# A change to a kernel

A Trainium2 kernel in raw Bass. Each change is traced through the code before it is run; then its result is given, and at the end why.

## The inputs

From the reference program:

~~~python
kernel_name = 'mk_adj_resnorm_d4_adj_r2_f84c0d'
~~~

The reference program's inputs, by name, type and shape:

~~~text
x: float32 [4096, 128]
adj: float32 [4096, 4096]
L0_gnn_w_global: float32 [1]
L0_gnn_w_local: float32 [4096]
L0_gnn_W_agg: float32 [128, 128]
L1_gnn_H_v: float32 [128, 1]
L2_gnn_W1: float32 [128, 16]
L2_gnn_W2: float32 [16, 128, 128]
L2_gnn_b: float32 [16, 128]
L3_gnn_W: float32 [128, 128]
L3_gnn_b: float32 [128]
~~~

## The kernel

This version passes the check below. Parts that the changes do not touch are left out, as marked.

~~~python
from contextlib import ExitStack
import concourse.bass as bass
from concourse import mybir
F32 = mybir.dt.float32
F32R = mybir.dt.float32r
BF16 = mybir.dt.bfloat16
ALU = mybir.AluOpType
ACT = mybir.ActivationFunctionType
P = 128
N = 4096
D = 128
TILES = N // P
GT = 4
GN = GT * P
GROUPS = N // GN
SLOT = 2048
RING = 8
PN = 2 * P
CHUNKS = RING
K = 16
EPS = 1e-5
BIG = 2.0 ** 80
def build(nc, x, adj_rows, adj_cols, w_global, w_local, w_agg, h_v, w1, w2, b2, w3t, b3, out):
    with ExitStack() as ctx:
        def sb(name, shape, dt=F32):
            return ctx.enter_context(nc.sbuf_tensor(name, shape, dt))
        def sem(name):
            return ctx.enter_context(nc.semaphore(name))
        KB = 1024
        arena = nc.sbuf_usable_end // 32 * 32 - 176 * KB
        def place(name, at_kb, shape, dt=F32):
            return nc.alloc_sbuf_tensor_at(name, shape, dt, offset=arena + at_kb * KB)
        XA = place("XA", 0, [P, TILES * D])
        XB = place("XB", 16, [P, TILES * D])
        SG = place("SG", 32, [P, TILES * D])
        h_hi = place("h_hi", 16, [P, TILES * D], F32R)
        h_lo = place("h_lo", 32, [P, TILES * D], F32R)
        ring = place("ring", 48, [P, RING, SLOT])
        eT = place("eT", 112, [P, 2, TILES, PN])
        a_hi = place("a_hi", 112, [P, 2, SLOT], F32R)
        a_lo = place("a_lo", 128, [P, 2, SLOT], F32R)
        w2_hi = place("w2_hi", 112, [D, K * D], F32R)
        w2_lo = place("w2_lo", 120, [D, K * D], F32R)
        terms = place("terms", 128, [P, K, D])
        s_hi = place("s_hi", 144, [P, TILES * D], F32R)
        s_lo = place("s_lo", 160, [P, TILES * D], F32R)
        w2_sb = sb("w2_sb", [P, K * D])
        penalty = w2_sb[:, :].bitcast(BF16)
        acc_sb = sb("acc_sb", [P, 4, GN])
        y = sb("y", [P, GT, D])
        xn = sb("xn", [P, GT, D])
        xT_sb = sb("xT_sb", [P, GN])
        tT_hi = sb("tT_hi", [P, P], F32R)
        tT_lo = sb("tT_lo", [P, P], F32R)
        ident = sb("ident", [P, P])
        wagg_sb = sb("wagg_sb", [D, D])
        w3t_sb = sb("w3t_sb", [D, D])
        w1_sb = sb("w1_sb", [D, K])
        w1_hi = sb("w1_hi", [D, K], F32R)
        w1_lo = sb("w1_lo", [D, K], F32R)
# ... lines 61 to 77 left out
        node_all = sb("node_all", [P, TILES * K])
        node_cur = sb("node_cur", [P, K])
        node4 = sb("node4", [P, GT * K])
        nodeT_sb = sb("nodeT_sb", [K, GN])
        acc = ctx.enter_context(nc.psum_tensor("acc", [P, 4, GN], F32))
        turn = ctx.enter_context(nc.psum_tensor("turn", [P, 2, GN], F32))
        nat = ctx.enter_context(nc.psum_tensor("nat", [P, GN], F32))
        xT = ctx.enter_context(nc.psum_tensor("xT", [P, GN], F32))
        nodeps = xT[:, 256:256 + K]
        landed = [sem(f"landed{i}") for i in range(RING)]
        x_landed = [sem(f"x_landed{i}") for i in range(CHUNKS)]
        small_landed = sem("small_landed")
        w2_landed = sem("w2_landed")
        stored = sem("stored")
        hi_done = sem("hi_done")
        lo_done = sem("lo_done")
        slot_used = sem("slot_used")
        x_hi_done = sem("x_hi_done")
        x_lo_done = sem("x_lo_done")
        ident_zero = sem("ident_zero")
# ... lines 98 to 103 left out
        acc_saved = sem("acc_saved")
        nat_done = sem("nat_done")
        nat_read = sem("nat_read")
# ... lines 107 to 133 left out
        p_xT = sem("p_xT")
        p_hi = sem("p_hi")
        p_lo = sem("p_lo")
        p_node = sem("p_node")
        p_node_saved = sem("p_node_saved")
        p_hw = sem("p_hw")
        p_hw_read = sem("p_hw_read")
        mix_done = sem("mix_done")
        mix_hi = sem("mix_hi")
        mix_lo = sem("mix_lo")
        node4_done = sem("node4_done")
        nodeT_done = sem("nodeT_done")
        nodeT_saved = sem("nodeT_saved")
        CUT2, CUT3 = 64, 96
        USED2, USED2B, USED3 = 64, 96, 128
        def cols(buf, start, width):
            return buf[:, start:start + width] if isinstance(start, int) else buf[:, bass.ds(start, width)]
        def tile(buf, t):
            return cols(buf, t * D, D)
        def group(buf, g):
            return cols(buf, g * GN, GN)
        def bank_of(b):
            return acc[:, b, :] if isinstance(b, int) else acc[:, bass.ds(b, 1), :].rearrange("p o n -> p (o n)")
# ... lines 157 to 160 left out
        def _(sp):
            def load(c, src, n, after=None, value=None):
                if after is not None:
                    sp.wait_ge(after, value)
                sp.dma_start(ring[:, c, :].rearrange("p (a n) -> p a n", a=src.shape[1]), src).then_inc(landed[c], 16)
            def columns(g, c):
                if isinstance(g, int):
                    return adj_cols[g:g + 1, :, c * SLOT:(c + 1) * SLOT].rearrange("o p n -> p o n")
                return adj_cols[bass.ds(g, 1), :, c * SLOT:(c + 1) * SLOT].rearrange("o p n -> p o n")
            def wide(t):
                part = slice(t * GN, (t + 1) * GN) if isinstance(t, int) else bass.ds(t * GN, GN)
                return adj_cols[0:4, :, part].rearrange("g p n -> p g n")
            def rows(t, half):
                return adj_rows[bass.ds(t, 1), :, half * SLOT:(half + 1) * SLOT].rearrange("o p n -> p o n")
            for c in range(CHUNKS):
                sp.dma_start(group(XA, c), group(x, c)).then_inc(x_landed[c], 16)
                load(c, columns(0, c), 0)
            with sp.Fori(1, GROUPS) as g:
                for c in range(CHUNKS):
                    load(c, columns(g, c), g, lo_done, g * RING + (c + 1 - RING))
            for c in range(CHUNKS):
                load(c, rows(c // 2, c % 2), GROUPS, lo_done, GROUPS * RING + (c + 1 - RING))
            with sp.Fori(1, GROUPS) as g:
                for c in range(CHUNKS):
                    load(c, rows(g * GT + c // 2, c % 2), g + GROUPS, turned, (g - 1) * (GT * CHUNKS) + 4 * (c + 1))
# ... lines 186 to 188 left out
                load(c, wide(c), 16, turned, (GROUPS - 1) * (GT * CHUNKS) + 4 * (c + 1))
            with sp.Fori(1, 4) as m:
                for c in range(CHUNKS):
                    load(c, wide(m * CHUNKS + c), m + 16, slot_used, (m - 1) * RING + (USED2 + c + 1))
            for c in range(CHUNKS):
                load(c, columns(4, c), 20, slot_used, 3 * RING + (USED2 + c + 1))
            with sp.Fori(5, GROUPS) as g:
                for c in range(CHUNKS):
                    load(c, columns(g, c), g + 16, lo_done, (g - 5) * RING + (CUT2 + c + 1))
            with sp.Fori(0, 4) as m:
                for c in range(CHUNKS):
                    load(c, wide(m * CHUNKS + c), m + 24, lo_done, m * RING + (CUT3 - RING + c + 1))
            with sp.Fori(4, GROUPS) as g:
                for c in range(CHUNKS):
                    load(c, columns(g, c), g + 24, lo_done, g * RING + (CUT3 - RING + c + 1))
            with sp.Fori(0, GROUPS) as g:
                sp.wait_ge(x_done, g + (3 * GROUPS + 1))
                sp.dma_start(out[bass.ds(g, 1), :, :, :].rearrange("o t p d -> p (o t) d"),
# ... lines 207 to 209 left out
        def _(pool):
            pool.memset(ident[:, :], 0.0).then_inc(ident_zero, 1)
            pool.memset(minus_half[:, :], -0.5).then_inc(consts, 1)
            pool.memset(ones_row[:, :], 1.0).then_inc(consts, 1)
            pool.wait_ge(ident_zero, 1)
            pool.affine_select(out=ident[:, :], in_=ident[:, :], compare_op=ALU.not_equal, fill=1.0, base=0,
                               pattern=[[-1, P]], channel_multiplier=1).then_inc(consts, 1)
            pool.wait_ge(consts, 3)
            with pool.Fori(0, 4 * GROUPS) as e:
                pool.wait_ge(var_done, e + 1)
                pool.tensor_tensor(rstd[:, :], var4[:, :], minus_half[:, :], ALU.pow).then_inc(rstd_done, 1)
        @block.scalar
        def _(act):
            for dst, src in ((wagg_sb[:, :], w_agg), (gate[:, 0:TILES], w_local), (gate[:, TILES:TILES + 1], w_global),
                             (hv_sb[:, :], h_v), (w1_sb[:, :], w1), (b2_sb[:, :], b2), (w3t_sb[:, :], w3t),
                             (b3_sb[:, :], b3)):
                act.dma_start(dst, src).then_inc(small_landed, 16)
            def high(c, rounds, free, b):
                act.wait_ge(landed[c], rounds * 16)
                if free is not None:
                    act.wait_ge(slot_used, free)
                act.activation(a_hi[:, b, :], ring[:, c, :], ACT.Copy).then_inc(hi_done, 1)
            def save_acc(complete, value, bank, k=0, turned_back=None):
                act.wait_ge(complete, value)
                if turned_back is not None:
                    act.wait_ge(nat_done, turned_back)
                act.activation(acc_sb[:, k, :], bank, ACT.Copy).then_inc(acc_saved, 1)
# ... lines 237 to 244 left out
            def save_scores(g):
                act.wait_ge(small_done, g + 1)
                act.activation(group(SG, g), turn[:, 0, :], ACT.Copy, scale=1.0 / BIG).then_inc(small_saved, 1)
            for c in range(CHUNKS):
                act.wait_ge(x_landed[c], 16)
                act.activation(group(s_hi, c), group(XA, c), ACT.Copy).then_inc(x_hi_done, 1)
                high(c, 1, c - 1 if c >= 2 else None, c % 2)
            act.wait_ge(small_landed, 16 * 8)
            act.activation(gate[:, :], gate[:, :], ACT.Exp, scale=-1.0).then_inc(gate_exp, 1)
            act.activation(w1_hi[:, :], w1_sb[:, :], ACT.Copy).then_inc(w1_hi_done, 1)
            def layer0(g):
                first = isinstance(g, int)
                for c in range(CHUNKS):
                    high(c, g + 1, g * RING + (c - 1), c % 2)
                    if c == 1:
                        save_acc(slot_used, g * RING, bank_of(0 if first else (g - 1) % 4),
                                 turned_back=None if first else g - 1)
                        if not first:
                            save_scores(g - 2)
                    if c == 6:
                        keep_xn(g - 1, group(XB, g - 1))
                    if c == 7:
                        save_xT(g - 1, first=first)
            layer0(1)
            with act.Fori(2, GROUPS) as g:
                layer0(g)
            last = GROUPS - 1
            save_acc(slot_used, GROUPS * RING, bank_of(last % 4), turned_back=last)
            save_scores(last - 1)
            save_xT(last)
            save_scores(last)
# ... lines 276 to 301 left out
            act.wait_ge(w2_landed, 16)
            act.wait_ge(weighed, 2 * GROUPS - 1)
            act.activation(w2_hi[:, :], w2_sb[:, :], ACT.Copy).then_inc(w2_hi_done, 1)
            def tile_high(t):
                act.wait_ge(p_xT, t + 1)
                if not (isinstance(t, int) and t == 0):
                    act.wait_ge(p_hw, t * 4)
                act.activation(tT_hi[:, :], xT[:, 0:P], ACT.Copy).then_inc(p_hi, 1)
            def mixture_high(t):
                act.wait_ge(mix_done, t + 1)
                act.activation(tile(s_hi, t), tile(SG, t), ACT.Copy).then_inc(mix_hi, 1)
            tile_high(0)
            save_acc(weighed, 2 * GROUPS, acc[:, 3, :], turned_back=2 * GROUPS - 1)
            with act.Fori(1, TILES) as t:
                tile_high(t)
                mixture_high(t - 1)
            mixture_high(TILES - 1)
            def node_in(g, first=False):
                if not first:
                    act.wait_ge(nodeT_done, g)
                act.activation(node4[:, :], cols(node_all, g * (GT * K), GT * K), ACT.Copy).then_inc(node4_done, 1)
            def node_turned(g):
                act.wait_ge(nodeT_done, g + 1)
                act.wait_ge(nat_done, g + 2 * GROUPS)
                act.activation(nodeT_sb[:, :], xT[0:K, :], ACT.Copy).then_inc(nodeT_saved, 1)
            def h_high(g):
                act.wait_ge(small_done, g + (GROUPS + 1))
                act.activation(group(h_hi, g), turn[:, 0, :], ACT.Copy).then_inc(small_saved, 1)
            def layer2(g):
                first = isinstance(g, int)
                for c in range(CHUNKS):
                    free = None if first and c < 2 else (g - 4) * RING + (USED2B + c - 1)
                    high(c, g + 17, free, c % 2)
                    if c == 0:
                        node_in(g - 4, first=first)
                    if c == 1:
                        save_acc(slot_used, USED2B, bank_of(g - 4), turned_back=g - 4 + 2 * GROUPS)
                        node_turned(g - 4)
                        if not first:
                            h_high(g - 5)
                    if c == 6:
                        keep_xn(g - 4 + 2 * GROUPS, group(XA, g - 4))
                    if c == 7:
                        save_xT(g - 4 + GROUPS)
# ... lines 346 to 348 left out
                layer2(g)
            act.wait_ge(nat_done, 2 * GROUPS + 4)
            for k in range(3):
                save_acc(slot_used, USED2B + (k + 1) * RING, acc[:, k, :], k)
            for t in range(2 * RING):
                high(t % RING, 25 + t // RING, USED3 + t - 1, t % 2)
                k = 4 + t // 4
                if t == 1:
                    save_acc(slot_used, USED3, acc[:, 3, :], 3)
                if t % 4 == 0:
                    h_high(k - 1)
                    node_in(k)
# ... lines 361 to 365 left out
            h_high(7)
            with act.Fori(2, 4) as m:
                for c in range(CHUNKS):
                    high(c, m + 25, m * RING + (USED3 + c - 1), c % 2)
            with act.Fori(4, GROUPS - 1) as g:
                for c in range(CHUNKS):
                    high(c, g + 25, g * RING + (USED3 + c - 1), c % 2)
                    if c in (1, 4):
                        e = (g - 4) * 2 + c // 4
                        save_acc(slot_used, g * RING + USED3, bank_of(e % 4), c // 4, turned_back=e + (3 * GROUPS - 1))
            for c in range(CHUNKS):
                high(c, GROUPS - 1 + 25, (GROUPS - 1) * RING + (USED3 + c - 1), c % 2)
                if c == 1:
                    save_acc(slot_used, USED3 + 7 * RING, acc[:, 2, :], 2)
            save_acc(slot_used, USED3 + 8 * RING, acc[:, 3, :], 3)
        @block.tensor
        def _(pe):
            pe.wait_ge(consts, 3)
            def three(dst, x_hi, x_lo, m_hi, m_lo, start, stop):
                pe.matmul(dst, x_hi, m_hi, start=start, stop=False)
                pe.matmul(dst, x_hi, m_lo, start=False, stop=False)
                return pe.matmul(dst, x_lo, m_hi, start=False, stop=stop)
            def group_chunk(cut, c, hi, lo, bank):
                pe.wait_ge(lo_done, cut)
                for a in range(4):
                    t = 4 * c + a
                    mm = three(bank, tile(hi, t), tile(lo, t), a_hi[:, c % 2, a * GN:(a + 1) * GN],
                               a_lo[:, c % 2, a * GN:(a + 1) * GN], t == 0, t == TILES - 1)
                mm.then_inc(slot_used, 1)
            def turn_back(e, k, weight, extra=False):
                pe.wait_ge(acc_saved, e + 1)
                if not (isinstance(e, int) and e == 0):
                    pe.wait_ge(nat_read, e)
                for q in range(GT):
                    mm = pe.matmul(nat[:, q * D:(q + 1) * D], acc_sb[:, k, q * P:(q + 1) * P], weight[:, :],
                                   start=True, stop=not extra)
                    if extra:
                        mm = pe.matmul(nat[:, q * D:(q + 1) * D], nodeT_sb[:, q * P:(q + 1) * P], b2_sb[:, :],
                                       start=False, stop=True)
                mm.then_inc(nat_done, 1)
# ... lines 406 to 414 left out
                pe.matmul(turn[:, 0, :], hv_wide[:, :], xT_sb[:, :], start=True, stop=True).then_inc(small_done, 1)
            for c in range(CHUNKS):
                pe.wait_ge(x_lo_done, c + 1)
                group_chunk(c + 1, c, s_hi, s_lo, acc[:, 0, :])
            pe.wait_ge(small_landed, 16 * 8)
            pe.wait_ge(hv_ready, 1)
            def layer0(g, four_ago=True):
                if four_ago:
                    pe.wait_ge(acc_saved, g - 3)
                for c in range(CHUNKS):
                    group_chunk(g * RING + (c + 1), c, s_hi, s_lo, bank_of(g % 4))
                    if c == 1:
                        turn_back(g - 1, 0, wagg_sb)
                    if c == 6:
                        turn_x(g - 1)
                    if c == 7:
                        scores(g - 1)
# ... lines 432 to 474 left out
            def turn_tile(t):
                if t >= TILES - GT:
                    pe.wait_ge(x_done, 2 * GROUPS)
                elif t == 0:
                    pe.wait_ge(x_done, 2 * GROUPS - 2)
                elif t == TILES - 2 * GT:
                    pe.wait_ge(x_done, 2 * GROUPS - 1)
                if t >= 1:
                    pe.wait_ge(p_lo, t)
                pe.transpose(xT[:, 0:P], tile(XA, t), ident[:, :]).then_inc(p_xT, 1)
            def node(t):
                pe.wait_ge(p_lo, t + 1)
                if t >= 1:
                    pe.wait_ge(p_node_saved, t)
                three(nodeps, tT_hi[:, :], tT_lo[:, :], w1_hi[:, :], w1_lo[:, :], True, True).then_inc(p_node, 1)
            def bases(t, c):
                n = 4 * t + c
                if n >= 2:
                    pe.wait_ge(p_hw_read, n - 1)
                part = slice(c * GN, (c + 1) * GN)
                three(turn[:, c % 2, :], tT_hi[:, :], tT_lo[:, :], w2_hi[:, part], w2_lo[:, part],
                      True, True).then_inc(p_hw, 1)
            turn_tile(0)
            weigh(GROUPS - 1, 1, range(TILES), acc[:, 3, :])
            pe.wait_ge(w1_cut, 1)
            pe.wait_ge(w2_cut, 1)
            for t in range(2):
                if t:
                    turn_tile(t)
                node(t)
                for c in range(4):
                    bases(t, c)
            turn_back(2 * GROUPS - 1, 0, ident)
            pe.wait_ge(acc_saved, 2 * GROUPS)
            for t in range(TILES):
                if t + 2 < TILES:
                    turn_tile(t + 2)
                pe.wait_ge(landed[t % RING], 16 * (2 * GROUPS + t // RING + 1))
                pe.wait_ge(mix_done, t + 1)
                for k in range(4):
                    mm = pe.matmul(acc[:, k, :], tile(SG, t), ring[:, t % RING, k * GN:(k + 1) * GN],
                                   start=(t == 0), stop=(t == TILES - 1))
                    if k == 3:
                        mm.then_inc(slot_used, 1)
                    if t + 2 < TILES:
                        if k == 0:
                            node(t + 2)
# ... lines 522 to 539 left out
            def layer2(g):
                for c in range(CHUNKS):
                    if c == 0:
                        turn_node(g - 4)
                        pe.wait_ge(acc_saved, g + (2 * GROUPS - 3))
                    group_chunk((g - 4) * RING + (CUT2 + c + 1), c, s_hi, s_lo, bank_of(g - 4))
                    if c == 1:
                        pe.wait_ge(nodeT_saved, g - 3)
                        turn_back(g + (2 * GROUPS - 4), 0, ident, extra=True)
                    if c == 6:
                        turn_x(g + (2 * GROUPS - 4))
                    if c == 7:
                        project(g - 4)
# ... lines 553 to 557 left out
            for t in range(TILES):
# ... lines 559 to 568 left out
                        turn_x(k + 2 * GROUPS)
                if t % 4 == 0:
                    pe.wait_ge(h_lo_done, t // GT + 1)
                pe.wait_ge(lo_done, CUT3 + t + 1)
                for a, (st, mv_) in enumerate(((h_hi, a_hi), (h_hi, a_lo), (h_lo, a_hi))):
                    for b in range(4):
                        mm = pe.matmul(acc[:, b, :], tile(st, t), mv_[:, t % 2, b * GN:(b + 1) * GN],
                                       start=(t == 0 and a == 0), stop=(t == TILES - 1 and a == 2))
                mm.then_inc(slot_used, 1)
            with pe.Fori(4, GROUPS - 1) as g:
                for c in range(CHUNKS):
                    if c == 0:
                        pe.wait_ge(acc_saved, (g - 4) * 2 + (3 * GROUPS + 1))
                    group_chunk(g * RING + (CUT3 + c + 1), c, h_hi, h_lo, bank_of(g - 4))
                    if c in (2, 5):
                        turn_back((g - 4) * 2 + (3 * GROUPS + c // 4), c // 4, ident)
            for c in range(CHUNKS):
                group_chunk((GROUPS - 1) * RING + (CUT3 + c + 1), c, h_hi, h_lo, acc[:, 3, :])
                if c == 2:
                    turn_back(3 * GROUPS + 6, 2, ident)
            turn_back(3 * GROUPS + 7, 3, ident)
        @block.vector
        def _(dve):
            flat_y = y[:, :, :].rearrange("p t d -> p (t d)")
            def low(c, cut, b):
                dve.wait_ge(hi_done, cut)
                dve.tensor_tensor(a_lo[:, b, :], ring[:, c, :], a_hi[:, b, :].bitcast(F32),
                                  ALU.subtract).then_inc(lo_done, 1)
            def norm_stats(e):
                for q in range(GT):
                    bn = dve.bn_stats(stats[:, q, :], y[:, q, :])
# ... lines 600 to 618 left out
            for c in range(CHUNKS):
                dve.wait_ge(x_hi_done, c + 1)
                dve.tensor_tensor(group(s_lo, c), group(XA, c), group(s_hi, c).bitcast(F32),
                                  ALU.subtract).then_inc(x_lo_done, 1)
                low(c, c + 1, c % 2)
            dve.wait_ge(small_landed, 16 * 8)
            dve.tensor_copy(hv_wide[:, :], hv_sb[:, 0:1].to_broadcast([D, P])).then_inc(hv_ready, 1)
            dve.wait_ge(w1_hi_done, 1)
# ... lines 627 to 651 left out
            def layer0(g):
                first = isinstance(g, int)
                for c in range(CHUNKS):
                    low(c, g * RING + (c + 1), c % 2)
                    if c == 2:
                        residual0(g - 1)
                    if c == 3:
                        stats0(g - 1)
                    if c == 4:
                        norm_var(g - 1)
                    if c == 5:
                        if not first:
                            dve.wait_ge(xn_kept, g - 1)
                        norm_out(g - 1, in_xn)
# ... lines 666 to 733 left out
            inverse(GROUPS - 1)
            dve.wait_ge(w2_hi_done, 1)
            dve.tensor_tensor(w2_lo[:, :], w2_sb[:, :], w2_hi[:, :].bitcast(F32), ALU.subtract).then_inc(w2_cut, 1)
            def tile_low(t):
                dve.wait_ge(p_hi, t + 1)
                dve.tensor_tensor(tT_lo[:, :], xT[:, 0:P], tT_hi[:, :].bitcast(F32), ALU.subtract).then_inc(p_lo, 1)
            def mixture(t):
                dve.wait_ge(p_node, t + 1)
                dve.tensor_copy(node_cur[:, :], nodeps)
                dve.tensor_copy(cols(node_all, t * K, K), nodeps).then_inc(p_node_saved, 1)
                dve.wait_ge(p_node_saved, t + 1)
                for c in range(4):
                    dve.wait_ge(p_hw, t * 4 + (c + 1))
                    dve.tensor_tensor(terms[:, 4 * c:4 * c + 4, :],
                                      turn[:, c % 2, :].rearrange("p (k f) -> p k f", k=4),
                                      node_cur[:, 4 * c:4 * c + 4].rearrange("p (k o) -> p k o", o=1).to_broadcast([P, 4, D]),
                                      ALU.mult).then_inc(p_hw_read, 1)
                dve.wait_ge(p_hw_read, t * 4 + 4)
                dve.tensor_reduce(tile(SG, t), terms[:, :, :].rearrange("p k f -> p f k"),
                                  mybir.AxisListType.X, ALU.add).then_inc(mix_done, 1)
            def mixture_low(t):
                dve.wait_ge(mix_hi, t + 1)
                dve.tensor_tensor(tile(s_lo, t), tile(SG, t), tile(s_hi, t).bitcast(F32),
                                  ALU.subtract).then_inc(mix_lo, 1)
            tile_low(0)
            mixture(0)
            tile_low(1)
            mixture(1)
            mixture_low(0)
            finish1(GROUPS - 1)
            with dve.Fori(2, TILES) as t:
                tile_low(t)
                mixture(t)
                mixture_low(t - 1)
            mixture_low(TILES - 1)
            def residual2(g):
                e = g + 2 * GROUPS
# ... lines 771 to 774 left out
            def h_low(g):
                dve.wait_ge(small_saved, g + (GROUPS + 1))
                dve.tensor_tensor(group(h_lo, g), turn[:, 0, :], group(h_hi, g).bitcast(F32),
                                  ALU.subtract).then_inc(h_lo_done, 1)
# ... lines 779 to 782 left out
            def layer2(g):
                first = isinstance(g, int)
                for c in range(CHUNKS):
                    low(c, (g - 4) * RING + (CUT2 + c + 1), c % 2)
                    if c == 1 and not first:
                        h_low(g - 5)
                    if c == 2:
                        residual2(g - 4)
                    if c == 3:
                        dve.wait_ge(nat_read, g + (2 * GROUPS - 3))
                        norm_stats(g + (2 * GROUPS - 4))
                    if c == 4:
                        norm_var(g + (2 * GROUPS - 4))
                    if c == 5:
                        out2(g - 4)
            layer2(4)
            with dve.Fori(5, GROUPS) as g:
                layer2(g)
            for t in range(2 * RING):
                low(t % RING, CUT3 + t + 1, t % 2)
                k = 4 + t // 4
                if t % 4 == 0:
                    h_low(k - 1)
# ... lines 806 to 812 left out
            h_low(7)
            with dve.Fori(2, 4) as m:
                for c in range(CHUNKS):
                    low(c, m * RING + (CUT3 + c + 1), c % 2)
            def residual3(g):
                e = g + 3 * GROUPS
                dve.wait_ge(x_done, e)
# ... lines 820 to 824 left out
            dve.wait_ge(xn_kept, 2 * GROUPS)
            def layer3(g, epilogues):
                for c in range(CHUNKS):
                    low(c, g * RING + (CUT3 + c + 1), c % 2)
                    if c >= 2 and (c - 2) // 3 < len(epilogues):
                        e = epilogues[(c - 2) // 3]
                        if c in (2, 5):
# ... lines 832 to 844 left out
_OUT = (GROUPS, GT, P, D)
def kernel(**inputs):
# ... lines 847 to 867 left out
    for name, value in laid.items():
        value = np.ascontiguousarray(value)
        arrays[f"in_{name}"] = value
        args.append(nc.dram_tensor(f"in_{name}", value.shape, mybir.dt.from_np(value.dtype), kind="ExternalInput").ap())
    args.append(nc.dram_tensor("out", _OUT, F32, kind="ExternalOutput").ap())
# ... lines 873 to 876 left out
~~~

## The check

Each version is built for the chip and then run in the instruction-level simulator with its race detector on. The run must end, and the outputs must be finite and agree with the reference within bounds. A version can fail by a data race, a semaphore race, a deadlock, NaN or inf, wrong values, a read of memory that it has not written, or a refusal by the build. The simulator fills memory that was never written with NaN and refuses most reads of bytes that still belong to an earlier tile.

## Change 1, to the kernel above

~~~diff
--- before.py
+++ after.py
@@ -16,6 +16,8 @@
 SLOT = 2048
 RING = 8
 PN = 2 * P
+CUT = SLOT // 2
+ROUND = 2 * RING
 CHUNKS = RING
 K = 16
 EPS = 1e-5
@@ -37,8 +39,8 @@
         h_lo = place("h_lo", 32, [P, TILES * D], F32R)
         ring = place("ring", 48, [P, RING, SLOT])
         eT = place("eT", 112, [P, 2, TILES, PN])
-        a_hi = place("a_hi", 112, [P, 2, SLOT], F32R)
-        a_lo = place("a_lo", 128, [P, 2, SLOT], F32R)
+        a_hi = place("a_hi", 112, [P, 4, CUT], F32R)
+        a_lo = place("a_lo", 128, [P, 4, CUT], F32R)
         w2_hi = place("w2_hi", 112, [D, K * D], F32R)
         w2_lo = place("w2_lo", 120, [D, K * D], F32R)
         terms = place("terms", 128, [P, K, D])
@@ -50,8 +52,8 @@
         y = sb("y", [P, GT, D])
         xn = sb("xn", [P, GT, D])
         xT_sb = sb("xT_sb", [P, GN])
-        tT_hi = sb("tT_hi", [P, P], F32R)
-        tT_lo = sb("tT_lo", [P, P], F32R)
+        tT_hi = sb("tT_hi", [P, 2, P], F32R)
+        tT_lo = sb("tT_lo", [P, 2, P], F32R)
         ident = sb("ident", [P, P])
         wagg_sb = sb("wagg_sb", [D, D])
         w3t_sb = sb("w3t_sb", [D, D])
@@ -78,12 +80,13 @@
         node_all = sb("node_all", [P, TILES * K])
         node_cur = sb("node_cur", [P, K])
         node4 = sb("node4", [P, GT * K])
-        nodeT_sb = sb("nodeT_sb", [K, GN])
+        nodeT_sb = w2_sb[0:K, 0:GN]
+        assert nc.sbuf_base <= arena
         acc = ctx.enter_context(nc.psum_tensor("acc", [P, 4, GN], F32))
         turn = ctx.enter_context(nc.psum_tensor("turn", [P, 2, GN], F32))
         nat = ctx.enter_context(nc.psum_tensor("nat", [P, GN], F32))
         xT = ctx.enter_context(nc.psum_tensor("xT", [P, GN], F32))
-        nodeps = xT[:, 256:256 + K]
+        nodeps = nat[:, 0:K]
         landed = [sem(f"landed{i}") for i in range(RING)]
         x_landed = [sem(f"x_landed{i}") for i in range(CHUNKS)]
         small_landed = sem("small_landed")
@@ -91,7 +94,7 @@
         stored = sem("stored")
         hi_done = sem("hi_done")
         lo_done = sem("lo_done")
-        slot_used = sem("slot_used")
+        used = sem("used")
         x_hi_done = sem("x_hi_done")
         x_lo_done = sem("x_lo_done")
         ident_zero = sem("ident_zero")
@@ -144,8 +147,11 @@
         node4_done = sem("node4_done")
         nodeT_done = sem("nodeT_done")
         nodeT_saved = sem("nodeT_saved")
-        CUT2, CUT3 = 64, 96
-        USED2, USED2B, USED3 = 64, 96, 128
+        CUT2 = GROUPS * ROUND
+        CUT3 = CUT2 + 4 * ROUND
+        USED2 = CUT2
+        USED2B = USED2 + TILES
+        USED3 = USED2B + 4 * ROUND
         def cols(buf, start, width):
             return buf[:, start:start + width] if isinstance(start, int) else buf[:, bass.ds(start, width)]
         def tile(buf, t):
@@ -177,9 +183,9 @@
                 load(c, columns(0, c), 0)
             with sp.Fori(1, GROUPS) as g:
                 for c in range(CHUNKS):
-                    load(c, columns(g, c), g, lo_done, g * RING + (c + 1 - RING))
+                    load(c, columns(g, c), g, lo_done, g * ROUND + (2 * (c + 1) - ROUND))
             for c in range(CHUNKS):
-                load(c, rows(c // 2, c % 2), GROUPS, lo_done, GROUPS * RING + (c + 1 - RING))
+                load(c, rows(c // 2, c % 2), GROUPS, lo_done, (GROUPS - 1) * ROUND + 2 * (c + 1))
             with sp.Fori(1, GROUPS) as g:
                 for c in range(CHUNKS):
                     load(c, rows(g * GT + c // 2, c % 2), g + GROUPS, turned, (g - 1) * (GT * CHUNKS) + 4 * (c + 1))
@@ -189,18 +195,18 @@
                 load(c, wide(c), 16, turned, (GROUPS - 1) * (GT * CHUNKS) + 4 * (c + 1))
             with sp.Fori(1, 4) as m:
                 for c in range(CHUNKS):
-                    load(c, wide(m * CHUNKS + c), m + 16, slot_used, (m - 1) * RING + (USED2 + c + 1))
+                    load(c, wide(m * CHUNKS + c), m + 16, used, (m - 1) * RING + (USED2 + c + 1))
             for c in range(CHUNKS):
-                load(c, columns(4, c), 20, slot_used, 3 * RING + (USED2 + c + 1))
+                load(c, columns(4, c), 20, used, 3 * RING + (USED2 + c + 1))
             with sp.Fori(5, GROUPS) as g:
                 for c in range(CHUNKS):
-                    load(c, columns(g, c), g + 16, lo_done, (g - 5) * RING + (CUT2 + c + 1))
+                    load(c, columns(g, c), g + 16, lo_done, (g - 5) * ROUND + (CUT2 + 2 * (c + 1)))
             with sp.Fori(0, 4) as m:
                 for c in range(CHUNKS):
-                    load(c, wide(m * CHUNKS + c), m + 24, lo_done, m * RING + (CUT3 - RING + c + 1))
+                    load(c, wide(m * CHUNKS + c), m + 24, lo_done, m * ROUND + (CUT3 - ROUND + 2 * (c + 1)))
             with sp.Fori(4, GROUPS) as g:
                 for c in range(CHUNKS):
-                    load(c, columns(g, c), g + 24, lo_done, g * RING + (CUT3 - RING + c + 1))
+                    load(c, columns(g, c), g + 24, lo_done, g * ROUND + (CUT3 - ROUND + 2 * (c + 1)))
             with sp.Fori(0, GROUPS) as g:
                 sp.wait_ge(x_done, g + (3 * GROUPS + 1))
                 sp.dma_start(out[bass.ds(g, 1), :, :, :].rearrange("o t p d -> p (o t) d"),
@@ -224,11 +230,13 @@
                              (hv_sb[:, :], h_v), (w1_sb[:, :], w1), (b2_sb[:, :], b2), (w3t_sb[:, :], w3t),
                              (b3_sb[:, :], b3)):
                 act.dma_start(dst, src).then_inc(small_landed, 16)
-            def high(c, rounds, free, b):
+            def high(c, rounds, before):
                 act.wait_ge(landed[c], rounds * 16)
-                if free is not None:
-                    act.wait_ge(slot_used, free)
-                act.activation(a_hi[:, b, :], ring[:, c, :], ACT.Copy).then_inc(hi_done, 1)
+                for h in range(2):
+                    if before is not None and not (isinstance(before, int) and before + h < 4):
+                        act.wait_ge(used, before + (h - 3))
+                    act.activation(a_hi[:, (2 * c + h) % 4, :], ring[:, c, h * CUT:(h + 1) * CUT],
+                                   ACT.Copy).then_inc(hi_done, 1)
             def save_acc(complete, value, bank, k=0, turned_back=None):
                 act.wait_ge(complete, value)
                 if turned_back is not None:
@@ -248,16 +256,16 @@
             for c in range(CHUNKS):
                 act.wait_ge(x_landed[c], 16)
                 act.activation(group(s_hi, c), group(XA, c), ACT.Copy).then_inc(x_hi_done, 1)
-                high(c, 1, c - 1 if c >= 2 else None, c % 2)
+                high(c, 1, 2 * c)
             act.wait_ge(small_landed, 16 * 8)
             act.activation(gate[:, :], gate[:, :], ACT.Exp, scale=-1.0).then_inc(gate_exp, 1)
             act.activation(w1_hi[:, :], w1_sb[:, :], ACT.Copy).then_inc(w1_hi_done, 1)
             def layer0(g):
                 first = isinstance(g, int)
                 for c in range(CHUNKS):
-                    high(c, g + 1, g * RING + (c - 1), c % 2)
+                    high(c, g + 1, g * ROUND + 2 * c)
                     if c == 1:
-                        save_acc(slot_used, g * RING, bank_of(0 if first else (g - 1) % 4),
+                        save_acc(used, g * ROUND, bank_of(0 if first else (g - 1) % 4),
                                  turned_back=None if first else g - 1)
                         if not first:
                             save_scores(g - 2)
@@ -269,7 +277,7 @@
             with act.Fori(2, GROUPS) as g:
                 layer0(g)
             last = GROUPS - 1
-            save_acc(slot_used, GROUPS * RING, bank_of(last % 4), turned_back=last)
+            save_acc(used, GROUPS * ROUND, bank_of(last % 4), turned_back=last)
             save_scores(last - 1)
             save_xT(last)
             save_scores(last)
@@ -302,19 +310,22 @@
             act.wait_ge(w2_landed, 16)
             act.wait_ge(weighed, 2 * GROUPS - 1)
             act.activation(w2_hi[:, :], w2_sb[:, :], ACT.Copy).then_inc(w2_hi_done, 1)
-            def tile_high(t):
+            def tile_high(t, b):
                 act.wait_ge(p_xT, t + 1)
-                if not (isinstance(t, int) and t == 0):
-                    act.wait_ge(p_hw, t * 4)
-                act.activation(tT_hi[:, :], xT[:, 0:P], ACT.Copy).then_inc(p_hi, 1)
+                if not (isinstance(t, int) and t < 2):
+                    act.wait_ge(p_hw, t * 4 - 4)
+                act.activation(tT_hi[:, b, :], xT[:, 0:P], ACT.Copy).then_inc(p_hi, 1)
             def mixture_high(t):
                 act.wait_ge(mix_done, t + 1)
                 act.activation(tile(s_hi, t), tile(SG, t), ACT.Copy).then_inc(mix_hi, 1)
-            tile_high(0)
+            tile_high(0, 0)
+            tile_high(1, 1)
             save_acc(weighed, 2 * GROUPS, acc[:, 3, :], turned_back=2 * GROUPS - 1)
-            with act.Fori(1, TILES) as t:
-                tile_high(t)
-                mixture_high(t - 1)
+            with act.Fori(1, TILES // 2) as u:
+                for b in range(2):
+                    tile_high(u * 2 + b, b)
+                    mixture_high(u * 2 + (b - 2))
+            mixture_high(TILES - 2)
             mixture_high(TILES - 1)
             def node_in(g, first=False):
                 if not first:
@@ -330,12 +341,11 @@
             def layer2(g):
                 first = isinstance(g, int)
                 for c in range(CHUNKS):
-                    free = None if first and c < 2 else (g - 4) * RING + (USED2B + c - 1)
-                    high(c, g + 17, free, c % 2)
+                    high(c, g + 17, None if first and c < 2 else (g - 4) * ROUND + (USED2B + 2 * c))
                     if c == 0:
                         node_in(g - 4, first=first)
                     if c == 1:
-                        save_acc(slot_used, USED2B, bank_of(g - 4), turned_back=g - 4 + 2 * GROUPS)
+                        save_acc(used, USED2B, bank_of(g - 4), turned_back=g - 4 + 2 * GROUPS)
                         node_turned(g - 4)
                         if not first:
                             h_high(g - 5)
@@ -349,12 +359,12 @@
                 layer2(g)
             act.wait_ge(nat_done, 2 * GROUPS + 4)
             for k in range(3):
-                save_acc(slot_used, USED2B + (k + 1) * RING, acc[:, k, :], k)
+                save_acc(used, USED2B + (k + 1) * ROUND, acc[:, k, :], k)
             for t in range(2 * RING):
-                high(t % RING, 25 + t // RING, USED3 + t - 1, t % 2)
+                high(t % RING, 25 + t // RING, USED3 + 2 * t)
                 k = 4 + t // 4
                 if t == 1:
-                    save_acc(slot_used, USED3, acc[:, 3, :], 3)
+                    save_acc(used, USED3, acc[:, 3, :], 3)
                 if t % 4 == 0:
                     h_high(k - 1)
                     node_in(k)
@@ -366,18 +376,18 @@
             h_high(7)
             with act.Fori(2, 4) as m:
                 for c in range(CHUNKS):
-                    high(c, m + 25, m * RING + (USED3 + c - 1), c % 2)
+                    high(c, m + 25, m * ROUND + (USED3 + 2 * c))
             with act.Fori(4, GROUPS - 1) as g:
                 for c in range(CHUNKS):
-                    high(c, g + 25, g * RING + (USED3 + c - 1), c % 2)
+                    high(c, g + 25, g * ROUND + (USED3 + 2 * c))
                     if c in (1, 4):
                         e = (g - 4) * 2 + c // 4
-                        save_acc(slot_used, g * RING + USED3, bank_of(e % 4), c // 4, turned_back=e + (3 * GROUPS - 1))
+                        save_acc(used, g * ROUND + USED3, bank_of(e % 4), c // 4, turned_back=e + (3 * GROUPS - 1))
             for c in range(CHUNKS):
-                high(c, GROUPS - 1 + 25, (GROUPS - 1) * RING + (USED3 + c - 1), c % 2)
+                high(c, GROUPS - 1 + 25, (GROUPS - 1) * ROUND + (USED3 + 2 * c))
                 if c == 1:
-                    save_acc(slot_used, USED3 + 7 * RING, acc[:, 2, :], 2)
-            save_acc(slot_used, USED3 + 8 * RING, acc[:, 3, :], 3)
+                    save_acc(used, USED3 + 7 * ROUND, acc[:, 2, :], 2)
+            save_acc(used, USED3 + 8 * ROUND, acc[:, 3, :], 3)
         @block.tensor
         def _(pe):
             pe.wait_ge(consts, 3)
@@ -386,12 +396,14 @@
                 pe.matmul(dst, x_hi, m_lo, start=False, stop=False)
                 return pe.matmul(dst, x_lo, m_hi, start=False, stop=stop)
             def group_chunk(cut, c, hi, lo, bank):
-                pe.wait_ge(lo_done, cut)
-                for a in range(4):
-                    t = 4 * c + a
-                    mm = three(bank, tile(hi, t), tile(lo, t), a_hi[:, c % 2, a * GN:(a + 1) * GN],
-                               a_lo[:, c % 2, a * GN:(a + 1) * GN], t == 0, t == TILES - 1)
-                mm.then_inc(slot_used, 1)
+                for h in range(2):
+                    pe.wait_ge(lo_done, cut + (h + 1))
+                    b = (2 * c + h) % 4
+                    for a in range(2):
+                        t = 4 * c + 2 * h + a
+                        mm = three(bank, tile(hi, t), tile(lo, t), a_hi[:, b, a * GN:(a + 1) * GN],
+                                   a_lo[:, b, a * GN:(a + 1) * GN], t == 0, t == TILES - 1)
+                    mm.then_inc(used, 1)
             def turn_back(e, k, weight, extra=False):
                 pe.wait_ge(acc_saved, e + 1)
                 if not (isinstance(e, int) and e == 0):
@@ -415,14 +427,14 @@
                 pe.matmul(turn[:, 0, :], hv_wide[:, :], xT_sb[:, :], start=True, stop=True).then_inc(small_done, 1)
             for c in range(CHUNKS):
                 pe.wait_ge(x_lo_done, c + 1)
-                group_chunk(c + 1, c, s_hi, s_lo, acc[:, 0, :])
+                group_chunk(2 * c, c, s_hi, s_lo, acc[:, 0, :])
             pe.wait_ge(small_landed, 16 * 8)
             pe.wait_ge(hv_ready, 1)
             def layer0(g, four_ago=True):
                 if four_ago:
                     pe.wait_ge(acc_saved, g - 3)
                 for c in range(CHUNKS):
-                    group_chunk(g * RING + (c + 1), c, s_hi, s_lo, bank_of(g % 4))
+                    group_chunk(g * ROUND + 2 * c, c, s_hi, s_lo, bank_of(g % 4))
                     if c == 1:
                         turn_back(g - 1, 0, wagg_sb)
                     if c == 6:
@@ -486,36 +498,41 @@
                 pe.wait_ge(p_lo, t + 1)
                 if t >= 1:
                     pe.wait_ge(p_node_saved, t)
-                three(nodeps, tT_hi[:, :], tT_lo[:, :], w1_hi[:, :], w1_lo[:, :], True, True).then_inc(p_node, 1)
+                if t == 0:
+                    pe.wait_ge(nat_read, 2 * GROUPS - 1)
+                if t == 2:
+                    pe.wait_ge(nat_read, 2 * GROUPS)
+                three(nodeps, tT_hi[:, t % 2, :], tT_lo[:, t % 2, :], w1_hi[:, :], w1_lo[:, :], True, True).then_inc(p_node, 1)
             def bases(t, c):
                 n = 4 * t + c
                 if n >= 2:
                     pe.wait_ge(p_hw_read, n - 1)
                 part = slice(c * GN, (c + 1) * GN)
-                three(turn[:, c % 2, :], tT_hi[:, :], tT_lo[:, :], w2_hi[:, part], w2_lo[:, part],
+                three(turn[:, c % 2, :], tT_hi[:, t % 2, :], tT_lo[:, t % 2, :], w2_hi[:, part], w2_lo[:, part],
                       True, True).then_inc(p_hw, 1)
             turn_tile(0)
             weigh(GROUPS - 1, 1, range(TILES), acc[:, 3, :])
             pe.wait_ge(w1_cut, 1)
             pe.wait_ge(w2_cut, 1)
             for t in range(2):
-                if t:
-                    turn_tile(t)
+                if t == 0:
+                    turn_tile(1)
                 node(t)
                 for c in range(4):
                     bases(t, c)
+            pe.wait_ge(p_node_saved, 2)
             turn_back(2 * GROUPS - 1, 0, ident)
-            pe.wait_ge(acc_saved, 2 * GROUPS)
+            turn_tile(2)
             for t in range(TILES):
-                if t + 2 < TILES:
-                    turn_tile(t + 2)
+                if t + 3 < TILES:
+                    turn_tile(t + 3)
                 pe.wait_ge(landed[t % RING], 16 * (2 * GROUPS + t // RING + 1))
                 pe.wait_ge(mix_done, t + 1)
                 for k in range(4):
                     mm = pe.matmul(acc[:, k, :], tile(SG, t), ring[:, t % RING, k * GN:(k + 1) * GN],
                                    start=(t == 0), stop=(t == TILES - 1))
                     if k == 3:
-                        mm.then_inc(slot_used, 1)
+                        mm.then_inc(used, 1)
                     if t + 2 < TILES:
                         if k == 0:
                             node(t + 2)
@@ -542,7 +559,7 @@
                     if c == 0:
                         turn_node(g - 4)
                         pe.wait_ge(acc_saved, g + (2 * GROUPS - 3))
-                    group_chunk((g - 4) * RING + (CUT2 + c + 1), c, s_hi, s_lo, bank_of(g - 4))
+                    group_chunk((g - 4) * ROUND + (CUT2 + 2 * c), c, s_hi, s_lo, bank_of(g - 4))
                     if c == 1:
                         pe.wait_ge(nodeT_saved, g - 3)
                         turn_back(g + (2 * GROUPS - 4), 0, ident, extra=True)
@@ -569,31 +586,35 @@
                         turn_x(k + 2 * GROUPS)
                 if t % 4 == 0:
                     pe.wait_ge(h_lo_done, t // GT + 1)
-                pe.wait_ge(lo_done, CUT3 + t + 1)
-                for a, (st, mv_) in enumerate(((h_hi, a_hi), (h_hi, a_lo), (h_lo, a_hi))):
-                    for b in range(4):
-                        mm = pe.matmul(acc[:, b, :], tile(st, t), mv_[:, t % 2, b * GN:(b + 1) * GN],
-                                       start=(t == 0 and a == 0), stop=(t == TILES - 1 and a == 2))
-                mm.then_inc(slot_used, 1)
+                for h in range(2):
+                    pe.wait_ge(lo_done, CUT3 + 2 * t + h + 1)
+                    for a, (still, moving) in enumerate(((h_hi, a_hi), (h_hi, a_lo), (h_lo, a_hi))):
+                        for b in range(2):
+                            mm = pe.matmul(acc[:, 2 * h + b, :], tile(still, t),
+                                           moving[:, (2 * t + h) % 4, b * GN:(b + 1) * GN],
+                                           start=(t == 0 and a == 0), stop=(t == TILES - 1 and a == 2))
+                    mm.then_inc(used, 1)
             with pe.Fori(4, GROUPS - 1) as g:
                 for c in range(CHUNKS):
                     if c == 0:
                         pe.wait_ge(acc_saved, (g - 4) * 2 + (3 * GROUPS + 1))
-                    group_chunk(g * RING + (CUT3 + c + 1), c, h_hi, h_lo, bank_of(g - 4))
+                    group_chunk(g * ROUND + (CUT3 + 2 * c), c, h_hi, h_lo, bank_of(g - 4))
                     if c in (2, 5):
                         turn_back((g - 4) * 2 + (3 * GROUPS + c // 4), c // 4, ident)
             for c in range(CHUNKS):
-                group_chunk((GROUPS - 1) * RING + (CUT3 + c + 1), c, h_hi, h_lo, acc[:, 3, :])
+                group_chunk((GROUPS - 1) * ROUND + (CUT3 + 2 * c), c, h_hi, h_lo, acc[:, 3, :])
                 if c == 2:
                     turn_back(3 * GROUPS + 6, 2, ident)
             turn_back(3 * GROUPS + 7, 3, ident)
         @block.vector
         def _(dve):
             flat_y = y[:, :, :].rearrange("p t d -> p (t d)")
-            def low(c, cut, b):
-                dve.wait_ge(hi_done, cut)
-                dve.tensor_tensor(a_lo[:, b, :], ring[:, c, :], a_hi[:, b, :].bitcast(F32),
-                                  ALU.subtract).then_inc(lo_done, 1)
+            def low(c, cut):
+                for h in range(2):
+                    b = (2 * c + h) % 4
+                    dve.wait_ge(hi_done, cut + (h + 1))
+                    dve.tensor_tensor(a_lo[:, b, :], ring[:, c, h * CUT:(h + 1) * CUT], a_hi[:, b, :].bitcast(F32),
+                                      ALU.subtract).then_inc(lo_done, 1)
             def norm_stats(e):
                 for q in range(GT):
                     bn = dve.bn_stats(stats[:, q, :], y[:, q, :])
@@ -620,7 +641,7 @@
                 dve.wait_ge(x_hi_done, c + 1)
                 dve.tensor_tensor(group(s_lo, c), group(XA, c), group(s_hi, c).bitcast(F32),
                                   ALU.subtract).then_inc(x_lo_done, 1)
-                low(c, c + 1, c % 2)
+                low(c, 2 * c)
             dve.wait_ge(small_landed, 16 * 8)
             dve.tensor_copy(hv_wide[:, :], hv_sb[:, 0:1].to_broadcast([D, P])).then_inc(hv_ready, 1)
             dve.wait_ge(w1_hi_done, 1)
@@ -652,7 +673,7 @@
             def layer0(g):
                 first = isinstance(g, int)
                 for c in range(CHUNKS):
-                    low(c, g * RING + (c + 1), c % 2)
+                    low(c, g * ROUND + 2 * c)
                     if c == 2:
                         residual0(g - 1)
                     if c == 3:
@@ -734,10 +755,13 @@
             inverse(GROUPS - 1)
             dve.wait_ge(w2_hi_done, 1)
             dve.tensor_tensor(w2_lo[:, :], w2_sb[:, :], w2_hi[:, :].bitcast(F32), ALU.subtract).then_inc(w2_cut, 1)
-            def tile_low(t):
+            def tile_low(t, b):
                 dve.wait_ge(p_hi, t + 1)
-                dve.tensor_tensor(tT_lo[:, :], xT[:, 0:P], tT_hi[:, :].bitcast(F32), ALU.subtract).then_inc(p_lo, 1)
-            def mixture(t):
+                dve.tensor_tensor(tT_lo[:, b, :], xT[:, 0:P], tT_hi[:, b, :].bitcast(F32),
+                                  ALU.subtract).then_inc(p_lo, 1)
+            def mixture_terms(t):
+                if not (isinstance(t, int) and t == 0):
+                    dve.wait_ge(mix_done, t)
                 dve.wait_ge(p_node, t + 1)
                 dve.tensor_copy(node_cur[:, :], nodeps)
                 dve.tensor_copy(cols(node_all, t * K, K), nodeps).then_inc(p_node_saved, 1)
@@ -748,6 +772,7 @@
                                       turn[:, c % 2, :].rearrange("p (k f) -> p k f", k=4),
                                       node_cur[:, 4 * c:4 * c + 4].rearrange("p (k o) -> p k o", o=1).to_broadcast([P, 4, D]),
                                       ALU.mult).then_inc(p_hw_read, 1)
+            def mixture_sum(t):
                 dve.wait_ge(p_hw_read, t * 4 + 4)
                 dve.tensor_reduce(tile(SG, t), terms[:, :, :].rearrange("p k f -> p f k"),
                                   mybir.AxisListType.X, ALU.add).then_inc(mix_done, 1)
@@ -755,16 +780,27 @@
                 dve.wait_ge(mix_hi, t + 1)
                 dve.tensor_tensor(tile(s_lo, t), tile(SG, t), tile(s_hi, t).bitcast(F32),
                                   ALU.subtract).then_inc(mix_lo, 1)
-            tile_low(0)
-            mixture(0)
-            tile_low(1)
-            mixture(1)
-            mixture_low(0)
+            tile_low(0, 0)
+            for t in range(2):
+                mixture_terms(t)
+                if t == 0:
+                    tile_low(1, 1)
+                mixture_sum(t)
             finish1(GROUPS - 1)
-            with dve.Fori(2, TILES) as t:
-                tile_low(t)
-                mixture(t)
-                mixture_low(t - 1)
+            tile_low(2, 0)
+            with dve.Fori(1, TILES // 2 - 1) as u:
+                for b in range(2):
+                    mixture_terms(u * 2 + b)
+                    tile_low(u * 2 + (b + 1), (b + 1) % 2)
+                    mixture_sum(u * 2 + b)
+                    mixture_low(u * 2 + (b - 2))
+            for t in (TILES - 2, TILES - 1):
+                mixture_terms(t)
+                if t == TILES - 2:
+                    tile_low(TILES - 1, 1)
+                mixture_sum(t)
+                mixture_low(t - 2)
+            mixture_low(TILES - 2)
             mixture_low(TILES - 1)
             def residual2(g):
                 e = g + 2 * GROUPS
@@ -783,7 +819,7 @@
             def layer2(g):
                 first = isinstance(g, int)
                 for c in range(CHUNKS):
-                    low(c, (g - 4) * RING + (CUT2 + c + 1), c % 2)
+                    low(c, (g - 4) * ROUND + (CUT2 + 2 * c))
                     if c == 1 and not first:
                         h_low(g - 5)
                     if c == 2:
@@ -799,7 +835,7 @@
             with dve.Fori(5, GROUPS) as g:
                 layer2(g)
             for t in range(2 * RING):
-                low(t % RING, CUT3 + t + 1, t % 2)
+                low(t % RING, CUT3 + 2 * t)
                 k = 4 + t // 4
                 if t % 4 == 0:
                     h_low(k - 1)
@@ -813,7 +849,7 @@
             h_low(7)
             with dve.Fori(2, 4) as m:
                 for c in range(CHUNKS):
-                    low(c, m * RING + (CUT3 + c + 1), c % 2)
+                    low(c, m * ROUND + (CUT3 + 2 * c))
             def residual3(g):
                 e = g + 3 * GROUPS
                 dve.wait_ge(x_done, e)
@@ -825,7 +861,7 @@
             dve.wait_ge(xn_kept, 2 * GROUPS)
             def layer3(g, epilogues):
                 for c in range(CHUNKS):
-                    low(c, g * RING + (CUT3 + c + 1), c % 2)
+                    low(c, g * ROUND + (CUT3 + 2 * c))
                     if c >= 2 and (c - 2) // 3 < len(epilogues):
                         e = epilogues[(c - 2) // 3]
                         if c in (2, 5):
~~~

### Trace

1. Hunks in order.
- `CUT = 1024`, `ROUND = 16`; `a_hi`, `a_lo` become [P, 4, 1024], same bytes.
- `tT_hi`, `tT_lo` gain a second buffer.
- `nodeT_sb` becomes `w2_sb[0:K, 0:GN]`; an assert on `nc.sbuf_base`; `nodeps` moves from the `xT` bank to `nat[:, 0:K]`.
- `slot_used` becomes `used`; CUT2 = 128, CUT3 = 192, USED2 = 128, USED2B = 160, USED3 = 224.
- Sync: load waits on `lo_done` and `used` rescaled.
- Scalar: `high` makes two halves; `save_acc` values rescaled; `tile_high(t, b)`, new loop order.
- Tensor: `group_chunk` in halves; `node` gains `nat_read` waits; `turn_tile` runs one tile earlier; `pe.wait_ge(p_node_saved, 2)` added; `pe.wait_ge(acc_saved, 2 * GROUPS)` removed; the last wide loop in halves.
- Vector: `low` in halves; `tile_low(t, b)`; `mixture` split; new order.

2. Half buffers, layer 0. Half n = 16g + 2c + h writes buffer n % 4 and waits `used >= n - 3`, the increment made when the matmuls of half n − 4 end. Halves 0 to 3 skip the wait (`before + h < 4`); half 4 waits for 1; half 127 waits for 124. `low` waits `hi_done >= n + 1`, the matmuls `lo_done >= n + 1`, so the rewrite of `a_lo` follows the same release. Closed by `act.wait_ge(used, before + (h - 3))`.

3. Ring refills. Slot c is last read by the second `low` of chunk c. For g = 1, c = 0 the load waits `lo_done >= 2`; the first `rows` load waits 112 + 2 = 114, last 128. Layer 2, g = 5: 128 + 2(c + 1). First last-layer load: 192 − 16 + 2 = 178, group 7 starting at 128 + 48 = 176. The wide loop adds 64, so 256 after it, and g = 4 waits 64 + 176 + 2 = 242, the second half of tile 24 in slot 0. All match.

4. Counts of `used`. 128 after layer 0, plus 32 from the mixture loop gives 160, plus 64 gives 224, plus 64, plus 64 gives 352 = `USED3 + 8 * ROUND`. In layer 2, c = 2 waits 160 + 4 − 3 = 161, the first half. The first wide tile waits 221, half 60 of layer 2, which used buffer 0. `save_acc(used, USED3 + 7 * ROUND, acc[:, 2, :], 2)` is 336, the end of g = 6 in bank 2. Consistent. In the wide loop each bank `2 * h + b` gets `start=True` at t = 0, a = 0.

5. `nodeT_sb` inside `w2_sb`. Last printed reader of `w2_sb` is the `w2_lo` subtract (`w2_cut`); the tensor engine waits on `w2_cut`, and `node_turned` waits `nodeT_done` from the later `turn_node`, which is left out. Partitions 0 to 15, F32, as before. The space change is +1 KiB for `tT`, −2 KiB for `nodeT_sb`, so the assert gains room.

6. `nodeps` in `nat`. `node(0)` waits `nat_read >= 15`, the read of turn-back 14. `turn_back(15)` overwrites the bank after `p_node_saved >= 2`. That increment rides on the second copy of `mixture_terms(1)`; the Trainium skill, "PSUM — Partial Sum Buffer", gives the vector queue as strict FIFO. `node(2)` waits `nat_read >= 16`. The reader is in `finish1`, left out.

7. The removed wait. The old line `pe.wait_ge(acc_saved, 2 * GROUPS)` guarded `acc[:, 3, :]` against the first `start=True` matmul of the t loop while `save_acc(weighed, 16, acc[:, 3, :])` reads it. `turn_back(15)` opens with `pe.wait_ge(acc_saved, e + 1)`, which is 16, the same value, and stands before the loop. Closed by that line.

8. Does the scalar order hang? Scalar: `tile_high(0, 0)`, `tile_high(1, 1)`, `save_acc`. `turn_tile(1)` needs `p_lo >= 1`, from `tile_low(0, 0)`, which needs only `p_hi >= 1`. Then `node(0)`, `bases(0, ·)` with `mixture_terms(0)` releasing `turn`, `tile_low(1, 1)` gives `p_lo = 2`, `node(1)` runs, `mixture_terms(1)` gives `p_node_saved = 2`, `save_acc` gives 16, `turn_back(15)` runs. This part advances.

9. The loop start. Tensor: `turn_tile(2)` needs `p_lo >= 2`, met. `turn_tile(3)` needs `p_lo >= 3`, from `tile_low(2, 0)`, behind `finish1(7)` (fed by `turn_back(15)`, already issued) and `p_hi >= 3`. `tile_high(2, 0)` needs `p_xT >= 3` and `p_hw >= 4`, both met. So tile 3 is turned. At t = 0, `mix_done >= 1` holds, `node(2)` needs `p_lo >= 3`, `p_node_saved >= 2`, `nat_read >= 16`. The `bases` calls of this loop are left out.

10. Steady state. At t = 1, `turn_tile(4)` needs `p_lo >= 4`: `tile_low(3, 1)` follows `mixture_terms(2)`, which needs `p_hw >= 12` from trip t = 0, and `p_hi >= 4`. Scalar order for u = 1: `tile_high(2)`, `mixture_high(0)`, `tile_high(3)` (`p_xT >= 4`, `p_hw >= 8`), `mixture_high(1)`. All met. Then vector `mixture_sum(2)`, `mixture_low(0)` (`mix_hi >= 1`), `mixture_terms(3)` needs `node(3)` at t = 1, which needs `p_lo >= 4`. `tile_low(4)` needs `tile_high(4)`: `p_xT >= 5`, `p_hw >= 12`, after `mixture_high(1)`. No cycle. Last trips: u = 14 ends with `tile_low(30, 0)`, `mixture_low(27)`; the tail gives `tile_low(31, 1)` and lows 28 to 31. Scalar covers highs 0 to 31 of both kinds. `turn_tile(31)` comes at t = 28.

11. `tT` reuse. `tile_high(t)` waits `p_hw >= 4t − 4`, the end of `bases(t − 2, 3)`; `node(t − 2)` was issued earlier, and the Trainium skill, "TensorE: Matmul & The Clock Gate", states that matmuls finish in program order. `tile_low(t − 2)`, the other reader, is covered by `p_xT >= t + 1` through `p_lo >= t`. `xT[:, 0:P]` goes transpose, scalar read, vector read, next transpose on `p_xT`, `p_hi`, `p_lo`.

12. `terms`, `node_cur`, `x_done`. `mixture_terms(t)` waits `mix_done >= t`, so the previous reduce and, through `p_hw_read`, the previous multiplies are complete before the rewrite. The `node_cur` copy has no increment of its own; one vector instruction and the `p_node_saved` wait lie between it and its use, which the Trainium skill, "VectorE: DVE Perf Modes", lists as removing the stale read. `turn_tile(1)` reads group 0 of `XA`, under the `x_done >= 14` wait of `turn_tile(0)`; tile 28 needs 16, from `finish1(7)`, which precedes the vector loop. After the loop, `turn_back(16)` rewrites `nat`; `mix_done >= 32` at t = 31 puts the last `nodeps` read before it.

13. Weighing. Every printed count agrees, no cycle appears, and no operand is new in kind. The riskiest new access is `nodeps` sharing the `nat` bank with `turn_back(15)` and its reader; it is closed by `pe.wait_ge(p_node_saved, 2)` and `pe.wait_ge(nat_read, 2 * GROUPS)`. Remaining doubt lies in the left-out `finish1`, `turn_node` and loop `bases`, where a race would be likelier than a hang. The version should pass.

Verdict before the run: it passes the check (chance of passing: 77 in 100).

### Result

The version passed the check.

## Why change 1 passed

A near version failed with a data race:

~~~text
PsumBankConflict: PSUM bank conflict (core 0): Activation READ(xT) and the earlier PE WRITE(xT) both use PSUM bank 7, partitions 0-31, and nothing orders them: the earlier instruction is PE instruction #2374 and engine Activation is only synchronized with PE instructions through #2373.
Prior Instruction I-3058 :  PE Matmult out=[dt.float32@xT_set+128:[[512, 128], [1, 128]]] in=[dt.float32@ident_set:[[128, 128], [1, 128]], dt.float32@XA_49_set+128:[[4096, 128], [1, 128]]] start_tensor_calc=True stop_tensor_calc=True is_transpose=True tile_size=(128, 128) tile_position=(0, 0)  update:S[p_xT]++1
[cut]
~~~

From that version to this one:

~~~diff
--- before.py
+++ after.py
@@ -81,10 +81,11 @@
         node_cur = sb("node_cur", [P, K])
         node4 = sb("node4", [P, GT * K])
-        nodeT_sb = sb("nodeT_sb", [K, GN])
+        nodeT_sb = w2_sb[0:K, 0:GN]
+        assert nc.sbuf_base <= arena
         acc = ctx.enter_context(nc.psum_tensor("acc", [P, 4, GN], F32))
         turn = ctx.enter_context(nc.psum_tensor("turn", [P, 2, GN], F32))
         nat = ctx.enter_context(nc.psum_tensor("nat", [P, GN], F32))
         xT = ctx.enter_context(nc.psum_tensor("xT", [P, GN], F32))
-        nodeps = xT[:, 256:256 + K]
+        nodeps = nat[:, 0:K]
         landed = [sem(f"landed{i}") for i in range(RING)]
         x_landed = [sem(f"x_landed{i}") for i in range(CHUNKS)]
@@ -314,5 +315,5 @@
                 if not (isinstance(t, int) and t < 2):
                     act.wait_ge(p_hw, t * 4 - 4)
-                act.activation(tT_hi[:, b, :], xT[:, b * P:(b + 1) * P], ACT.Copy).then_inc(p_hi, 1)
+                act.activation(tT_hi[:, b, :], xT[:, 0:P], ACT.Copy).then_inc(p_hi, 1)
             def mixture_high(t):
                 act.wait_ge(mix_done, t + 1)
@@ -491,11 +492,15 @@
                 elif t == TILES - 2 * GT:
                     pe.wait_ge(x_done, 2 * GROUPS - 1)
-                if t >= 2:
-                    pe.wait_ge(p_lo, t - 1)
-                pe.transpose(xT[:, t % 2 * P:(t % 2 + 1) * P], tile(XA, t), ident[:, :]).then_inc(p_xT, 1)
+                if t >= 1:
+                    pe.wait_ge(p_lo, t)
+                pe.transpose(xT[:, 0:P], tile(XA, t), ident[:, :]).then_inc(p_xT, 1)
             def node(t):
                 pe.wait_ge(p_lo, t + 1)
                 if t >= 1:
                     pe.wait_ge(p_node_saved, t)
+                if t == 0:
+                    pe.wait_ge(nat_read, 2 * GROUPS - 1)
+                if t == 2:
+                    pe.wait_ge(nat_read, 2 * GROUPS)
                 three(nodeps, tT_hi[:, t % 2, :], tT_lo[:, t % 2, :], w1_hi[:, :], w1_lo[:, :], True, True).then_inc(p_node, 1)
             def bases(t, c):
@@ -507,14 +512,15 @@
                       True, True).then_inc(p_hw, 1)
             turn_tile(0)
-            turn_tile(1)
             weigh(GROUPS - 1, 1, range(TILES), acc[:, 3, :])
             pe.wait_ge(w1_cut, 1)
             pe.wait_ge(w2_cut, 1)
             for t in range(2):
+                if t == 0:
+                    turn_tile(1)
                 node(t)
                 for c in range(4):
                     bases(t, c)
+            pe.wait_ge(p_node_saved, 2)
             turn_back(2 * GROUPS - 1, 0, ident)
-            pe.wait_ge(acc_saved, 2 * GROUPS)
             turn_tile(2)
             for t in range(TILES):
@@ -752,5 +758,5 @@
             def tile_low(t, b):
                 dve.wait_ge(p_hi, t + 1)
-                dve.tensor_tensor(tT_lo[:, b, :], xT[:, b * P:(b + 1) * P], tT_hi[:, b, :].bitcast(F32),
+                dve.tensor_tensor(tT_lo[:, b, :], xT[:, 0:P], tT_hi[:, b, :].bitcast(F32),
                                   ALU.subtract).then_inc(p_lo, 1)
             def mixture_terms(t):
~~~

The weakest place is the `xT` bank once `turn_tile` runs a tile earlier. The rule comes from the Trainium skill, "PSUM — Partial Sum Buffer": two engines must be kept apart per bank and quadrant, even on disjoint columns. The message agrees, naming bank 7, partitions 0-31.

The near version alternated halves with `xT[:, t % 2 * P:(t % 2 + 1) * P]` and waited only `pe.wait_ge(p_lo, t - 1)` from t = 2. The prior instruction I-3058 writes `xT_set+128` from `XA_49_set+128`, the transpose of tile 1, which had no `p_lo` wait. The Activation read is cut from the message, but Activation was synchronized only through #2373, the PE instruction just before that transpose; of the printed reads of `xT` this fits `tile_high(0, 0)`, which waits `p_xT >= 1`, the transpose of tile 0 only.

This version keeps one region, `xT[:, 0:P]`, under `pe.wait_ge(p_lo, t)`. `tile_low(t - 1)` raises `p_lo` after `p_hi >= t`, so both readers finish before the next transpose. The kernel before the change had the same wait.

`nodeps` also left the bank. With it in `xT`, `node(0)` after `turn_tile(1)` would be unordered against `tile_high(1, 1)` (not run). In `nat` it is guarded by the two `nat_read` waits and `pe.wait_ge(p_node_saved, 2)`. The simulator pass settles nothing about the chip.

The trace in hindsight. The forecast was right. Step 11 decided it: the chain transpose, scalar read, vector read, next transpose on `p_xT`, `p_hi`, `p_lo` is the one the near version broke, though the step argued by bytes and did not state the bank rule. Steps 6 and 7 closed the `nat` move and the removed `acc_saved` wait.

Steps 5, 6, 9, 10 and 12 rested on left-out lines: `turn_node`, `finish1` as the source of `nat_read >= 16` and `x_done >= 16`, and the loop's `bases` calls as the source of `p_hw >= 12`. The run settles those doubts for the simulator: no race and no hang.

To carry over. When a change lets a transpose or matmul run a tile ahead, check for each PSUM bank and quadrant, not each column range, that the new write is ordered, before or after, with every scalar and vector access of that bank and quadrant, including accesses to other views placed in it.
